# A change to a kernel

A Trainium2 kernel in raw Bass. Each change is traced through the code before it is run; then its result is given, and at the end why.

## The inputs

From the reference program:

~~~python
kernel_name = 'mk_decoder_postln_d1_seqx_r8_5c6ec9'
~~~

The reference program's inputs, by name, type and shape:

~~~text
x: float32 [16, 64, 256]
ctx_1024: float32 [16, 64, 128]
L0_attn_Wq: float32 [256, 256]
L0_attn_Wk: float32 [256, 256]
L0_attn_Wv: float32 [256, 256]
L0_attn_Wo: float32 [256, 256]
L0_attn_Wbeta: float32 [256, 16]
L0_attn_ln_w: float32 [16, 16]
L0_attn_ln_b: float32 [16, 16]
L0_attn_Wg1: float32 [256, 16]
L0_attn_Wg2: float32 [16, 256]
L0_attn_norm_w: float32 [256]
L0_xattn_Wq: float32 [256, 2048]
L0_xattn_Wk: float32 [128, 2048]
L0_xattn_Wv: float32 [128, 2048]
L0_xattn_Wo: float32 [2048, 256]
L0_xattn_gq: float32 [128]
L0_xattn_gk: float32 [128]
L0_ffn_w_gate_up: float32 [1408, 256]
L0_ffn_w_down: float32 [256, 704]
~~~

## The kernel

This version passes the check below. Parts that the changes do not touch are left out, as marked.

~~~python
from contextlib import ExitStack
import concourse.bass as bass
from concourse import mybir
F32 = mybir.dt.float32
BF16 = mybir.dt.bfloat16
ALU = mybir.AluOpType
ACT = mybir.ActivationFunctionType
AX = mybir.AxisListType
P = 128
B, T, D = 16, 64, 256
H, DH, C = 16, 16, 16
NCH = T // C
KT = D // P
XH, XD, CD = 16, 128, 128
FF = 704
NT = B * T // P
CW = KT * B * C
G = KT * B
# ... lines 19 to 24 left out
BANK = 512
# ... lines 26 to 28 left out
def decoder_block(nc, x, ctx_in, Wq, Wk, Wv, Wo, Wbeta, ln_w, ln_b, Wg1, Wg2, norm_w,
                  XWq, XWk, XWv, XWo, gq, gk, w1_in, w2_in, out):
    stack = ExitStack()
    with stack:
# ... lines 33 to 50 left out
        mask_h = place("mask_h", 32)
        tri = place("tri", C)
# ... lines 53 to 75 left out
        xt = place("xt", KT * B * T)
# ... lines 77 to 85 left out
        xn = place("xn", NT * D, over="kq")
        xwk = place("xwk", XH * XD)
        ctxt = place("ctxt", B * T)
# ... lines 89 to 92 left out
        qbR = place("qbR", NCH * CW)
        sgR = place("sgR", NCH * CW)
# ... lines 95 to 98 left out
        kR = place("kR", NCH * CW)
        tmp1 = place("tmp1", NCH * CW, over="ogt")
        wk, wq, wv = (place(n, KT * D) for n in ("wk", "wq", "wv"))
        wbeta = place("wbeta", KT * H)
        wbg = place("wbg", KT * P)
        wg1 = place("wg1", KT * DH)
        wg2 = place("wg2", D)
        bgt = place("bgt", B * T)
        ss = place("ss", NCH * G)
# ... lines 108 to 112 left out
        khR, sq, gwx, xh = (place(n, w) for n, w in (("khR", CW), ("sq", CW), ("gwx", 2 * CW), ("xh", CW)))
        gw, gx = gwx[:, 0:CW], gwx[:, CW:2 * CW]
        dd = place("dd", CW, over="khR")
        uR = place("uR", CW, over="sq")
        us_ = place("us_", CW, over="gwx")
        ub = place("ub", 2 * CW)
        st = place("st", 2 * CW)
        sup = place("sup", CW)
# ... lines 121 to 123 left out
        qhR, osq, oR = (place(n, CW) for n in ("qhR", "osq", "oR"))
        ovs, osd, ors = (place(n, G) for n in ("ovs", "osd", "ors"))
        cursor[0] = max(cursor[0], prelim_end)
        kb = place("kb", 2 * CW)
        wsc = place("wsc", 16)
        winv = place("winv", 16)
        ksq0, ksq1 = (place(n, BANK) for n in ("ksq0", "ksq1"))
        cursor[0] = at_of["ors"] + G
        ksq2 = place("ksq2", BANK)
        assert cursor[0] <= at_of["kb"]
# ... lines 134 to 152 left out
        qsq = place("qsq", 2 * BANK)
# ... lines 154 to 160 left out
        for n, at in enumerate((at_of["pR"], at_of["qbR"], at_of["sgR"], at_of["pR"] + KT * BANK)):
            cursor[0] = at
            xwq.append(place("xwq%d" % n, KT * BANK))
        cursor[0] = at_of["qbR"] + KT * BANK
        us = place("us", FF)
        assert cursor[0] <= at_of["sgR"]
        cursor[0] = at_of["sgR"] + KT * BANK
# ... lines 168 to 171 left out
        ps = stack.enter_context(nc.psum_tensor("ps", [P, 8 * BANK], F32))
        def bank(n, w=BANK, at=0):
            return ps[:, n * BANK + at:n * BANK + at + w]
        kroot = nc.dram_tensor("kroot", [2, B // 2, XH, T], F32).ap()
        kscale = nc.dram_tensor("kscale", [B, XH * T], F32).ap()
        sems = {}
        def sem(name):
            if name not in sems:
                sems[name] = stack.enter_context(nc.semaphore(name))
            return sems[name]
        def groups(ap, w):
            return ap.rearrange("p (g w) -> p g w", w=w)
        def spread(ap, n, w):
            return ap.rearrange("p (g o) -> p g o", o=1).broadcast_to([P, n, w])
        def per_feature(ap):
            return ap.rearrange("p (a o w) -> p a o w", o=1, w=32).broadcast_to([P, KT, B // 2, 32])
        def chunk4(ap):
            return ap.rearrange("p (a b w) -> p a b w", a=KT, w=32)
        def half_feature(ap, h):
            return ap[:, h * 32:(h + 1) * 32].rearrange("p (o w) -> p o w", o=1).broadcast_to([P, B // 2, 32])
        def mask_of(h):
            return mask_h[:, h * C:h * C + 1]
        kq_g = kq[:, :].rearrange("p (g t s) -> p t g s", t=2, s=C)
        EARLY = (slice(0, 2), slice(2, NT))
        def of_tiles(t, w, part):
            n = CW // KT // NT // w
            return t[:, 0:KT * NT * n * w].rearrange("p (a g w) -> p a g w", a=KT, w=w)[:, :, part.start * n:part.stop * n]
        def sums_of(t, part):
            return t[:, 0:G].rearrange("p (a g) -> p a g", a=KT)[:, :, 2 * part.start:2 * part.stop]
        def unit_of(n):
            return n % 2, n // 4 * 2 + n % 4 // 2
        jobs = []
# ... lines 204 to 221 stand in the diff
            job("s1", n, by="act")
        for n in range(4):
            job("w1t", n, by="act")
        for n in range(8):
            job("mvo", n, by="act")
        job("s2", 0, by="act")
        for n in range(2):
            job("w2t", n, by="act")
        index_of = {(k, key): n for n, (k, key, _) in enumerate(jobs)}
        def emptied_by(n):
            by = jobs[n][2]
            return sem("prep_" + by), sum(1 for j in jobs[:n + 1] if j[2] == by)
# ... lines 234 to 244 left out
        def turn_emptied(kind, i, n=0):
            at = turn_of[(kind, i, n)]
            by = turns[at][3]
            return sem("turn_" + by), sum(1 for t in turns[:at + 1] if t[3] == by)
# ... lines 249 to 252 left out
            tps += [("pt", i - 1, 0), ("pt", i - 1, 1)] * prev
            tps += [("qsum", i, 0)] * (cur and i != 1)
            tps += [("xqt", i - 2, 0)] * last2
            tps += [("qsum", i, 1), ("qss", i, 0)] * cur
            tps += [("x1t", i + 1, 0)] * nxt
        tp_of = {t: n for n, t in enumerate(tps)}
        block = stack.enter_context(nc.Block())
        @block.sync
        def _(sp):
            def load(dst, src, name):
                sp.dma_start(dst, src).then_inc(sem("ld_" + name), 16)
            def load_x():
# ... lines 265 to 271 stand in the diff
            load(w1n[:, :].rearrange("p (k n) -> p k n", n=D), w1_in.rearrange("(k p) n -> p k n", p=P), "w1")
            for t, v in ((wR, ln_w.rearrange("h e -> (h e)")), (bR, ln_b.rearrange("h e -> (h e)"))):
                for j in range(4):
                    src = v.rearrange("(o a j w) -> o j a w", o=1, j=4, w=32)[:, j]
                    load(t[32 * j:32 * j + 32, :].rearrange("p (a w) -> p a w", w=32), src.broadcast_to([32, KT, 32]), "vec")
            load(w2n[:, :].rearrange("p (k n) -> p k n", n=FF), w2_in.rearrange("(k p) n -> p k n", p=P), "w2")
            for half in range(2):
                load(ctx2[half * T:(half + 1) * T, :].rearrange("p (b c) -> p b c", c=CD), ctx_in.rearrange("b s c -> s b c"), "ctx")
            load(xwv[:, :], XWv, "xwv")
            load(xwo[:, :].rearrange("p (h n) -> p h n", n=D), XWo.rearrange("(h p) n -> p h n", p=XD), "xwo")
            load(xwk[:, :], XWk, "xwk")
            load(gks[:, 0:1], gk.rearrange("(p o) -> p o", o=1), "gain")
            for k in range(KT):
                load(nwc[:, k:k + 1], norm_w.rearrange("(k p o) -> k p o", p=P, o=1)[k], "nw")
            load(gqs[:, 0:1], gq.rearrange("(p o) -> p o", o=1), "gain")
            load(wo[:, :].rearrange("p (k n) -> p k n", k=KT), Wo.rearrange("(k p) n -> p k n", p=P), "wo")
# ... lines 288 to 295 left out
            def scales_out(half):
                sp.wait_ge(sem("k_inverted"), 1)
                sp.dma_start(kscale[half * B // 2:(half + 1) * B // 2, :].rearrange("b (h t) -> (b h) t", t=T),
# ... lines 299 to 306 left out
            def load_xwq(qn):
                load(xwq[qn][:, :].rearrange("p (k n) -> p k n", k=KT),
                     XWq[:, qn * BANK:(qn + 1) * BANK].rearrange("(k p) n -> p k n", p=P), "xwq%d" % qn)
            sp.wait_ge(sem("mg_done"), 2 * 2)
            load_xwq(0)
            load_x()
# ... lines 313 to 322 left out
            for half in range(2):
                load(ctx2[half * T:(half + 1) * T, :].rearrange("p (b c) -> p b c", c=CD), ctx_in.rearrange("b s c -> s b c"), "ctx")
# ... lines 325 to 336 left out
        @block.tensor
        def _(pe):
            mm = nc.tensor.matmul
            def wait(pair):
                pe.wait_ge(*pair)
            def open_job(kind, *key):
                n = index_of[(kind, key)]
                if n >= 8:
                    wait(emptied_by(n - 8))
                return n % 8
            def done(ins):
# ... lines 348 to 372 stand in the diff
                for k in range(KT):
# ... lines 374 to 385 stand in the diff
                for t in range(8):
# ... lines 387 to 392 stand in the diff
                for t in range(4):
                    h = n * 4 + t
                    last = nc.tensor.transpose(bank(bk, P, t * P), xwv[:, h * XD:(h + 1) * XD], ident[:, :])
                done(last)
            pe.wait_ge(sem("diag_ready"), 1)
            for n in range(3):
                bk = open_job("s1", n)
                w = min(BANK, NW1 * P - n * BANK)
                last = mm(bank(bk, w), ones[:, :], diag[:, n * BANK:n * BANK + w], start=True, stop=True)
                done(last)
            pe.wait_ge(sem("w1q_ready"), 1)
            for n in range(4):
                k, part = n // 2, n % 2
                bk = open_job("w1t", n)
# ... lines 407 to 410 left out
                done(last)
            pe.wait_ge(sem("ld_xwo"), 16)
            wait(emptied_by(index_of[("xwvt", (3,))]))
            for n in range(8):
                bk = open_job("mvo", n)
                for t in range(2):
                    h = n * 2 + t
                    last = mm(bank(bk, D, t * D), xwvt[:, h * CD:(h + 1) * CD], xwo[:, h * D:(h + 1) * D], start=True, stop=True)
                done(last)
            wait(emptied_by(index_of[("s1", (2,))]))
            pe.wait_ge(sem("diag_ready"), 2)
            bk = open_job("s2", 0)
            done(mm(bank(bk, D), ones[:, :], diag[:, 0:D], start=True, stop=True))
            pe.wait_ge(sem("w2q_ready"), 1)
            for n in range(2):
                bk = open_job("w2t", n)
# ... lines 427 to 433 left out
                done(last)
            def warm(bk, n):
                for _ in range(n):
                    mm(bank(bk), ident_b[:, :], w1t[:, 0:BANK], start=True, stop=True)
            def key_sum(n):
# ... lines 439 to 442 left out
                mm(bank(5)[rows, :], onehot[:, at:at + 32], ksq[n % 4][:, :], start=h < 2, stop=h >= XH - 2).then_inc(sem("k_summed"), 1)
            def key_unit(n):
                if n == 0:
                    pe.wait_ge(sem("ld_xwk"), 16)
                if n < NKU:
# ... lines 448 to 450 left out
                    mm(bank(6 + n % 2), xwk[:, h * XD:(h + 1) * XD], ctxt[:, half * BANK:(half + 1) * BANK], start=True, stop=True)\
# ... lines 452 to 455 left out
            def tiles(h):
                for g in range(h * B, (h + 1) * B):
                    for j in range(4):
                        yield g, j, slice(32 * j, 32 * j + 32)
            def scores_ttt(c, h):
# ... lines 461 to 464 left out
                for g, j, part in tiles(h):
                    col = ((c * G + g) * 2 + 1) * C
                    last = mm(ps[part, 4 * BANK + g * C:4 * BANK + (g + 1) * C], kb[part, g * 32:(g + 1) * 32],
                              kq[part, col:col + C], start=True, stop=True)
                last.then_inc(sem("a_done"), 1)
            def state_products(c, h):
                pe.wait_ge(sem("s_ready"), 2 * (c - 1) + h + 1)
                for g, j, part in tiles(h):
                    col = (c * G + g) * 2 * C
                    last = mm(ps[part, g * GW:g * GW + 2 * C], st[part, g * 32:(g + 1) * 32],
                              kq[part, col:col + 2 * C], start=g % (BANK // GW) == 0, stop=False, skip_group_check=True)
                last.then_inc(sem("kh_done"), 1)
            def own_terms(c, h):
# ... lines 478 to 480 left out
                w = C + 32 if c < NCH - 1 else C
                for g, j, part in tiles(h):
                    last = mm(ps[part, g * GW + C:g * GW + C + w], ub[part, g * 32:(g + 1) * 32],
                              ak[part, g * (C + 32):g * (C + 32) + w],
                              start=c == 0 and g % (BANK // GW) == 0, stop=True, skip_group_check=True)
                last.then_inc(sem("mg_done"), 1)
            wait(emptied_by(max(n for n in range(len(jobs)) if n % 8 == 4)))
            scores_ttt(0, 0)
            scores_ttt(0, 1)
            for by in ("act", "dve"):
                pe.wait_ge(sem("prep_" + by), sum(1 for j in jobs if j[2] == by))
# ... lines 492 to 514 left out
            def open_turn(kind, i, n=0):
                at = turn_of[(kind, i, n)]
                if at >= 2:
                    wait(turn_emptied(*turns[at - 2][:3]))
# ... lines 519 to 586 left out
            def attention_out(i, heads):
                for h in heads:
                    if h == 0:
                        wait(turn_emptied("cp", i, 3))
                        open_turn("y", i)
                    last = mm(bank(6 + turn_of[("y", i, 0)] % 2, D), cxp[:, h * P:(h + 1) * P], mvo[:, h * D:(h + 1) * D],
# ... lines 593 to 602 left out
            def gate_up(i, pieces):
                pe.wait_ge(sem("tp_evac"), tp_of[("xqt", i, 0)] + 1)
                for n in pieces:
                    bk = open_turn("gu", i, n)
                    col = (n % 2) * FF + (n // 2) * FP
                    for k in range(KT):
                        last = mm(bank(bk, FP), xqt[:, k * P:(k + 1) * P], w1t[:, k * 2 * FF + col:k * 2 * FF + col + FP],
# ... lines 610 to 619 left out
            def ffn_down(i):
                pe.wait_ge(sem("tp_evac"), tp_of[("hqt", i, 0)] + 1)
                bk = open_turn("down", i)
                for k in range(NK2):
                    w = P if k < NK2 - 1 else FFL
                    last = mm(bank(bk, D), hqt[0:w, k * P:(k + 1) * P], w2t[0:w, k * D:(k + 1) * D], start=k == 0, stop=k == NK2 - 1)
                turn_done(last)
            def ttt_out(i):
                pe.wait_ge(sem("o_feat"), NCH if i < 2 else NCH + 1)
                bk = open_turn("wo", i)
                for k in range(KT):
                    last = mm(bank(bk, D), ogt[:, k * B * T + i * P:k * B * T + (i + 1) * P], wo[:, k * D:(k + 1) * D],
                              start=k == 0, stop=k == KT - 1)
                turn_done(last)
            def x1_transpose(i):
                pe.wait_ge(sem("x1_ready"), i + 1)
                bk = open_tp("x1t", i, 0)
                for k in range(KT):
                    last = nc.tensor.transpose(bank(bk, P, k * P), xn[:, i * D + k * P:i * D + (k + 1) * P], ident[:, :])
# ... lines 639 to 688 left out
                    square_sums(i, 1)
                if last2:
                    gate_up(i - 2, range(2, 4))
                if cur:
                    scores(i, range(8, XH))
                    sums_by_token(i)
                if prev:
                    attention_out(i - 1, range(0, 8))
                if nxt:
                    x1_transpose(i + 1)
                if prev:
                    attention_out(i - 1, range(8, XH))
        @block.scalar
        def _(act):
            A = nc.scalar.activation
            act.wait_ge(sem("wg2_zero"), 1)
            for m in range(H // KT):
                act.dma_start(wg2[m * DH + KT:m * DH + 2 * KT, :], Wg2[m * KT:(m + 1) * KT, :]).then_inc(sem("ld_wg2"), 16)
            def emptied(ins):
                ins.then_inc(sem("prep_act"), 1)
            def job_at(kind, *key):
                n = index_of[(kind, key)]
# ... lines 711 to 719 stand in the diff
                for half in range(2):
                    bk = job_at("q", hh, half)
                    o = kq[:, :].rearrange("p (c a b t s) -> p c a t b s", c=NCH, a=KT, b=B, t=2)
                    for c in range(2):
                        ins = A(o[:, half * 2 + c, hh, 1], bank(bk, CW // 2, c * (CW // 2)).rearrange("p (b s) -> p b s", s=C), ACT.Silu)
                    emptied(ins)
            act.wait_ge(sem("k_sumsq"), 1)
            act.wait_ge(sem("consts"), 2)
            A(sd[:, :], ss[:, :], ACT.Sqrt, bias=eps_t[:, 0:1], scale=1.0).then_inc(sem("k_root"), 1)
            def chunk_halves(t, hh, half):
                return t[:, half * 2 * CW:(half + 1) * 2 * CW].rearrange("p (c a w) -> p c a w", c=2, a=KT)[:, :, hh]
            act.wait_ge(sem("k_sumsq"), 1)
            for half in range(2):
                bk = job_at("beta", half)
                A(bgt[:, half * BANK:(half + 1) * BANK], bank(bk), ACT.Copy).then_inc(sem("bg_copied"), 1)
# ... lines 735 to 748 stand in the diff
            for n in range(3):
                bk = job_at("s1", n)
                w = min(BANK, NW1 * P - n * BANK)
                emptied(A(s1[:, n * BANK:n * BANK + w], bank(bk, w), ACT.Copy))
            for n in range(4):
                bk = job_at("w1t", n)
                k, part = n // 2, n % 2
                lo, hi = (0, 6) if part == 0 else (6, NW1)
                emptied(A(w1t[:, (k * NW1 + lo) * P:(k * NW1 + hi) * P], bank(bk).bitcast(BF16)[:, 0:(hi - lo) * P], ACT.Copy))
            def k_blocks(c):
                if c >= 1:
                    act.wait_ge(sem("a_done"), 2 * c)
                    act.wait_ge(sem("kbr_ready"), c)
                for h in range(2):
                    A(kb[:, :].rearrange("p (g h s) -> p h g s", h=2, s=C)[:, h], kq_g[:, 0, c * G:(c + 1) * G],
                      ACT.Copy, scale=mask_of(h)).then_inc(sem("kb_ready"), 1)
            act.wait_ge(sem("masks"), 2)
            act.wait_ge(sem("k_feat"), 1)
            k_blocks(0)
            for n in range(8):
                bk = job_at("mvo", n)
                emptied(A(mvo[:, n * BANK:(n + 1) * BANK], bank(bk), ACT.Copy))
            bk = job_at("s2", 0)
            emptied(A(s2[:, :], bank(bk, D), ACT.Copy))
            bk = job_at("w2t", 0)
            emptied(A(w2t[:, 0:3 * D], bank(bk).bitcast(BF16)[:, 0:3 * D], ACT.Copy))
            bk = job_at("w2t", 1)
            A(w2t[:, 3 * D:5 * D], bank(bk).bitcast(BF16)[:, 0:2 * D], ACT.Copy)
            emptied(A(w2t[0:FFL, 5 * D:6 * D], bank(bk)[0:FFL, :].bitcast(BF16)[:, 2 * D:3 * D], ACT.Copy))
# ... lines 778 to 780 left out
            for k in range(KT):
                A(wo[:, k * D:(k + 1) * D], wo[:, k * D:(k + 1) * D], ACT.Copy, scale=nwc[:, k:k + 1]).then_inc(sem("wo_scaled"), 1)
            A(gks[:, 1:2], gks[:, 0:1], ACT.Copy, scale=gqs[:, 0:1]).then_inc(sem("gains"), 1)
            act.wait_ge(sem("gains"), 1)
            act.wait_ge(sem("consts"), 2)
            def key_unit(n):
                if n < NKU:
# ... lines 788 to 793 left out
                    A(o, bank(6 + n % 2).rearrange("p (i t) -> p i t", t=P), ACT.Copy, scale=gks[:, 1:2]).then_inc(sem("key_emptied"), 1)
# ... lines 795 to 797 left out
            def root_of(src, dst, ready, n, done):
                act.wait_ge(sem(ready), n)
                A(dst, src, ACT.Sqrt, bias=eps_t[:, 0:1], scale=1.0 / DH).then_inc(sem(done), 1)
            def state_root(c, h):
                own = slice(h * B, (h + 1) * B)
# ... lines 803 to 811 left out
            def last_root(n):
                part = EARLY[n // 2]
                act.wait_ge(sem("last_sums"), n + 1)
                A(sums_of(sdc, part), sums_of(vs, part), ACT.Sqrt, bias=eps_t[:, 0:1], scale=1.0 / DH).then_inc(sem("last_sd"), 1)
# ... lines 816 to 847 left out
            def turn(kind, i, n=0):
                at = turn_of[(kind, i, n)]
# ... lines 850 to 853 left out
            def q_copy(i, qn):
# ... lines 855 to 858 left out
                A(qt[:, qn * BANK:(qn + 1) * BANK], bank(n % 2), ACT.Copy).then_inc(sem("q_copied"), 1)
            def q_square(i, qn):
# ... lines 861 to 864 left out
                A(qsq[:, (n % 2) * BANK:(n % 2 + 1) * BANK], bank(n % 2), ACT.Square).then_inc(sem("q_squared"), 1)
# ... lines 866 to 868 left out
            def tp_out(kind, i, n=0):
                at = tp_of[(kind, i, n)]
                src = bank(2 + at % 2)
                act.wait_ge(sem("tp_done"), at + 1)
                if kind == "qsum":
                    ins = A(qsum[:, n * P:(n + 1) * P], src[:, 0:P], ACT.Copy)
                elif kind == "qss":
                    if i >= 1:
                        act.wait_ge(sem("rq_ready"), i)
                        ins = A(qraw_ss[:, :], src[:, 0:XH], ACT.Copy)
                    else:
                        ins = A(qraw_ss[:, :], src[:, 0:XH], ACT.Sqrt, bias=eps_t[:, 1:2], scale=1.0 / XD)
                elif kind == "pt":
                    ins = A(pt[:, n * BANK:(n + 1) * BANK], src, ACT.Copy)
                elif kind == "xqt":
                    ins = A(xqt[:, :], src.bitcast(BF16)[:, 0:KT * P], ACT.Copy)
                elif kind == "hqt":
                    o = src.bitcast(BF16)
                    A(hqt[:, 0:(NK2 - 1) * P], o[:, 0:(NK2 - 1) * P], ACT.Copy)
                    ins = A(hqt[0:FFL, (NK2 - 1) * P:NK2 * P], o[0:FFL, (NK2 - 1) * P:NK2 * P], ACT.Copy)
                else:
                    if i >= 2:
                        act.wait_ge(sem("q_done"), 4 * (i - 2) + 4)
                    ins = A(x1t[:, (i % 2) * D:(i % 2 + 1) * D], src[:, 0:D], ACT.Copy)
                ins.then_inc(sem("tp_evac"), 1)
            def context_out(i, n):
# ... lines 895 to 899 left out
                freed(A(o, bank(bk).rearrange("p (h q) -> p h q", q=T), ACT.Copy))
# ... lines 901 to 956 left out
        def _(dve):
            V = nc.vector
            steps = [0]
            def step(ins):
                steps[0] += 1
                ins.then_inc(sem("dve_step"), 1)
                dve.wait_ge(sem("dve_step"), steps[0])
            def emptied(ins):
                ins.then_inc(sem("prep_dve"), 1)
            def job_at(kind, *key):
                n = index_of[(kind, key)]
                dve.wait_ge(sem("job_done"), n + 1)
                return n % 8
            ffn_weights = {"w1": (w1n, NW1, D, w1q, slice(0, NW1)), "w2": (w2n, KT, FF, w2q, slice(NW1, NW1 + KT))}
            def weights_scale(name):
                src, n, w, q, at = ffn_weights[name]
                dve.wait_ge(sem("ld_" + name), 16)
                step(V.tensor_reduce(winv[:, at], groups(src[:, 0:n * w], w), AX.X, ALU.max, apply_absolute_value=True))
                step(V.tensor_scalar(wsc[:, at], winv[:, at], 1.0 / 127.0, Q_EPS, ALU.mult, ALU.max))
                V.reciprocal(winv[:, at], wsc[:, at]).then_inc(sem(name + "_scale"), 1)
            def weights_rounded(name):
# ... lines 978 to 983 stand in the diff
                o = wbg[:, k * P:(k + 1) * P].rearrange("p (m r a) -> p m r a", r=DH // KT, a=KT)
                V.tensor_copy(o, wbeta[:, k * H:(k + 1) * H].rearrange("p (a m o) -> p m o a", a=KT, o=1)
# ... lines 986 to 1009 stand in the diff
                for half in range(2):
                    bk = job_at("v", hh, half)
                    emptied(V.transpose(row_major(pR, hh, half), bank(bk).rearrange("p (c w) -> p c w", c=2)))
            dve.wait_ge(sem("k_root"), 1)
            step(V.reciprocal(ss[:, :], sd[:, :]))
            V.tensor_tensor(groups(kR[:, :], DH), groups(kR[:, :], DH), spread(ss[:, :], NCH * G, DH), ALU.mult)\
                .then_inc(sem("k_rows"), 1)
            dve.wait_ge(sem("k_rows"), 1)
            V.transpose(kq_g[:, 0], kR[:, :]).then_inc(sem("k_feat"), 1)
            dve.wait_ge(sem("prep_act"), emptied_by(index_of[("beta", (1,))])[1])
            V.transpose(sgR[:, 0:B * T], tmp1[:, 0:B * T]).then_inc(sem("tmp_free"), 1)
            dve.wait_ge(sem("tmp_free"), 1)
            step(V.tensor_scalar(negeta[:, :].rearrange("p (c a m) -> p c a m", c=NCH, a=KT),
                                 sgR[:, 0:B * T].rearrange("p (c m d) -> p c d m", c=NCH, d=DH)[:, :, 0:KT], -2.0, None, ALU.mult))
            weights_rounded("w1")
            dve.wait_ge(sem("prep_dve"), sum(1 for j in jobs if j[2] == "dve"))
            V.tensor_tensor(pR[:, :], kR[:, :], pR[:, :], ALU.subtract).then_inc(sem("kv_rows"), 1)
            weights_scale("w2")
            dve.wait_ge(sem("prep_act"), emptied_by(index_of[("q", (1, 1))])[1])
            V.transpose(qbR[:, :], kq_g[:, 1]).then_inc(sem("q_rows"), 1)
            dve.wait_ge(sem("prep_act"), emptied_by(index_of[("gate", (1, 1))])[1])
            V.transpose(sgR[:, :], tmp1[:, :]).then_inc(sem("g_rows"), 1)
            weights_rounded("w2")
            ak_g = groups(ak[:, :], C + 32)
            def kb_rows(c):
                dve.wait_ge(sem("kb_ready"), 2 * (c + 1))
                if c == 0:
                    dve.wait_ge(sem("job_done"), index_of[("ctxt", (1,))] + 1)
                if c >= 1:
                    dve.wait_ge(sem("mg_done"), 2 * c)
                V.transpose(ak_g[:, :, C:C + 32], groups(kb[:, :], 32)).then_inc(sem("kbr_ready"), 1)
            def a_masked(c):
                dve.wait_ge(sem("a_done"), 2 * (c + 1))
                m = tri[:, :].rearrange("p (o s) -> p o s", o=1).broadcast_to([P, G, C])
                V.tensor_tensor(ak_g[:, :, 0:C], groups(bank(4), C), m, ALU.mult).then_inc(sem("at_ready"), 1)
            def half_bank(h, lo, hi):
                return ps[:, h * B * GW:(h + 1) * B * GW].rearrange("p (g w) -> p g w", w=GW)[:, :, lo:hi]
            def half_of(t, h, w):
                return groups(t[:, h * B * w:(h + 1) * B * w], w)
            def half(t, h, w=CW // 2):
                return t[:, h * w:(h + 1) * w]
            def state_read(c, h):
                dve.wait_ge(sem("kh_done"), 2 * (c - 1) + h + 1)
                step(V.transpose(half_of(khR, h, C), half_bank(h, 0, C)))
                step(V.tensor_tensor(half(sq, h), half(khR, h), half(khR, h), ALU.mult))
                V.tensor_reduce(half(vs, h, B), groups(half(sq, h), DH), AX.X, ALU.add).then_inc(sem("vs_ready"), 1)
            def chain(c, h):
                at = c * CW + h * CW // 2
                p = pR[:, at:at + CW // 2]
                ne = negeta[:, c * G + h * B:c * G + (h + 1) * B]
                gwx_h = half(gwx, h, CW)
                gw, gx = gwx_h[:, 0:CW // 2], gwx_h[:, CW // 2:CW]
                m12_h = half(m12, h, G)
                m1, m2 = m12_h[:, 0:B], m12_h[:, B:G]
                x, d, u, usw, r, n = half(xh, h), half(dd, h), half(uR, h), half(us_, h), half(rs, h, B), half(rn, h, B)
                if c == 0:
                    dve.wait_ge(sem("kv_rows"), 1)
                    dve.wait_ge(sem("p_rows"), 1)
                    step(V.tensor_reduce(m1, groups(p, DH), AX.X, ALU.add))
                    step(V.tensor_scalar(n, ne, TTT_EPS ** -0.5, None, ALU.mult))
                    step(V.scalar_tensor_tensor(out=groups(d, DH), in0=spread(m1, B, DH), scalar=-1.0 / DH,
                                                in1=groups(p, DH), op0=ALU.mult, op1=ALU.add))
                else:
                    dve.wait_ge(sem("sd_ready"), 2 * (c - 1) + h + 1)
                    step(V.reciprocal(r, half(sdc, h, B)))
                    step(V.tensor_tensor(groups(x, DH), groups(half(khR, h), DH), spread(r, B, DH), ALU.mult))
                    step(V.tensor_tensor(groups(gw, 32), groups(x, 32), half_feature(w2R, h), ALU.mult))
                    dve.wait_ge(sem("p_rows"), c + 1)
                    step(V.tensor_tensor(gw, gw, p, ALU.add))
                    step(V.tensor_tensor(gx, gw, x, ALU.mult))
                    V.tensor_tensor(n, r, ne, ALU.mult)
                    step(V.tensor_reduce(m12_h, groups(gwx_h, DH), AX.X, ALU.add))
                    step(V.scalar_tensor_tensor(out=groups(d, DH), in0=spread(m1, B, DH), scalar=-1.0 / DH,
                                                in1=groups(gw, DH), op0=ALU.mult, op1=ALU.add))
                    step(V.tensor_tensor(groups(gx, DH), groups(x, DH), spread(m2, B, DH), ALU.mult))
                    step(V.scalar_tensor_tensor(out=d, in0=gx, scalar=-1.0 / DH, in1=d, op0=ALU.mult, op1=ALU.add))
                step(V.tensor_tensor(groups(u, DH), groups(d, DH), spread(n, B, DH), ALU.mult))
                V.stream_shuffle(usw, u, [(n + C) % 32 for n in range(32)]).then_inc(sem("u_swapped"), 1)
                if c >= 1:
                    dve.wait_ge(sem("mg_done"), 2 * (c - 1) + h + 1)
                def ub_part(m, odd):
                    o = half(ub, h, CW).rearrange("p (m o h e) -> p o h m e", o=2, h=2, e=DH)[:, odd, m]
                    src = (u if m == odd else usw).rearrange("p (m h e) -> p h m e", h=2, e=DH)[:, m]
# ... lines 1093 to 1098 left out
            def after_own_terms(c, h):
                dve.wait_ge(sem("mg_done"), 2 * c + h + 1)
                V.transpose(half_of(qhR, h, C), half_bank(h, C, 2 * C)).then_inc(sem("qh_read"), 1)
                if c < NCH - 1:
                    own = slice(h * CW, (h + 1) * CW)
                    dve.wait_ge(sem("qh_read"), 2 * c + h + 1)
                    if c == 0:
                        V.transpose(groups(st[:, own], 32), half_bank(h, 2 * C, GW)).then_inc(sem("s_ready"), 1)
                    else:
                        step(V.transpose(groups(sup[:, :], 32), half_bank(h, 2 * C, GW)))
                        V.tensor_tensor(st[:, own], st[:, own], sup[:, :], ALU.add).then_inc(sem("s_ready"), 1)
                        dve.wait_ge(sem("s_ready"), 2 * c + h + 1)
            def output_sums(n):
                dve.wait_ge(sem("o_squared"), n)
                V.tensor_reduce(ovs[:, :], groups(osq[:, :], DH), AX.X, ALU.add).then_inc(sem("ovs_ready"), 1)
# ... lines 1114 to 1117 left out
            def mean_square(x):
                step(V.tensor_tensor(osq[:, :], x, x, ALU.mult))
                V.tensor_reduce(ovs[:, :], groups(osq[:, :], DH), AX.X, ALU.add).then_inc(sem("ovs_ready"), 1)
            def out_normed():
                step(V.tensor_tensor(groups(oR[:, :], DH), groups(qhR[:, :], DH), spread(ors[:, :], G, DH), ALU.mult))
            def out_gated(c):
                own = slice(c * CW, (c + 1) * CW)
                dve.wait_ge(sem("out_terms"), 2 * c + 2)
                step(V.tensor_tensor(oR[:, :], oR[:, :], sgR[:, own], ALU.mult))
                V.tensor_tensor(oR[:, :], oR[:, :], qbR[:, own], ALU.add).then_inc(sem("og_ready"), 1)
                dve.wait_ge(sem("og_ready"), c + 1)
            def out_c(c):
                step(V.tensor_tensor(groups(oR[:, :], DH), groups(oR[:, :], DH), spread(ors[:, :], G, DH), ALU.mult))
                o = ogt[:, :].rearrange("p (a b c s) -> p c a b s", a=KT, b=B, c=NCH)[:, c]
# ... lines 1132 to 1157 left out
            def last_square(src, n):
                part = EARLY[n // 2]
                x = of_tiles(src, DH, part)
                step(V.tensor_tensor(of_tiles(xh, DH, part), x, x, ALU.mult))
                V.tensor_reduce(sums_of(vs, part), of_tiles(xh, DH, part), AX.X, ALU.add).then_inc(sem("last_sums"), 1)
            def last_scale(src, n):
# ... lines 1164 to 1167 left out
                r = r.rearrange("p a (g o) -> p a g o", o=1).broadcast_to([P, KT, r.shape[2], DH])
                step(V.tensor_tensor(of_tiles(sup, DH, part), of_tiles(src, DH, part), r, ALU.mult))
            def last_gate(n):
                part, own = EARLY[n // 2], slice((NCH - 1) * CW, NCH * CW)
# ... lines 1172 to 1174 left out
                step(V.tensor_tensor(o, o, of_tiles(qbR[:, own], 32, part), ALU.add))
            def last_out(n):
                part = EARLY[n // 2]
                o = ogt[:, :].rearrange("p (a b c s) -> p c a b s", a=KT, b=B, c=NCH)[:, NCH - 1, :, 2 * part.start:2 * part.stop]
# ... lines 1179 to 1190 left out
            def turn(kind, i, n=0):
                at = turn_of[(kind, i, n)]
                dve.wait_ge(sem("turn_done"), at + 1)
                return 6 + at % 2
            def freed(ins, kind, i, n=0):
                ins.then_inc(sem("turn_dve"), 1)
                dve.wait_ge(*turn_emptied(kind, i, n))
# ... lines 1198 to 1208 left out
            def quantise(dst, src, scale_to):
                step(V.tensor_reduce(am[:, 0:1], src, AX.X, ALU.max, apply_absolute_value=True))
                step(V.tensor_scalar(scale_to, am[:, 0:1], 1.0 / 127.0, Q_EPS, ALU.mult, ALU.max))
                step(V.reciprocal(inv[:, 0:1], scale_to))
                step(V.tensor_scalar(dst[0], src, inv[:, 0:1], ROUND, ALU.mult, ALU.add))
                return V.tensor_scalar(dst[1], dst[0], ROUND, None, ALU.subtract)
            def sh_of(t):
                return sh[:, 8 * (t % 2):8 * (t % 2) + 1]
            def x3_out(t):
                step(V.scalar_tensor_tensor(out=rr[:, :], in0=yd[:, :], scalar=sh_of(t), in1=x2[:, (t % 3) * D:(t % 3 + 1) * D],
                                            op0=ALU.mult, op1=ALU.add))
                norm_stats(rr[:, :])
                if t >= 2:
# ... lines 1222 to 1228 stand in the diff
                    last_gate(2)
                    last_square(sup, 3)
                    key_scales()
                    last_scale(sup, 3)
                    last_out(2)
                if nxt2:
                    bk = turn("wo", i + 2)
                    freed(V.tensor_tensor(rw[:, :], bank(bk, D), xn[:, (i + 2) * D:(i + 3) * D], ALU.add), "wo", i + 2)
                if last3:
                    bk = turn("down", i - 3)
                    freed(V.tensor_tensor(yd[:, :], bank(bk, D), s2[:, :], ALU.mult), "down", i - 3)
                if last3 and i != NT + 1:
                    x3_out(i - 3)
                if nxt2:
# ... lines 1243 to 1245 left out
                    norm_apply(xn[:, (i + 2) * D:(i + 3) * D], rw[:, :]).then_inc(sem("x1_ready"), 1)
# ... lines 1247 to 1255 left out
                if cur:
                    z = pr[:, (i % 2) * XH * T:(i % 2 + 1) * XH * T]
                    s = ps[:, 4 * BANK:6 * BANK]
# ... lines 1259 to 1264 left out
                    step(V.tensor_reduce(mx[:, :], groups(z, T), AX.X, ALU.max))
                    V.tensor_tensor(groups(z, T), groups(z, T), spread(mx[:, :], XH, T), ALU.subtract).then_inc(sem("s_shifted"), 1)
                    if i == 0:
# ... lines 1268 to 1271 left out
                        V.tensor_tensor(groups(z, T), groups(z, T), spread(rq[:, :], XH, T), ALU.mult).then_inc(sem("z_ready"), 1)
# ... lines 1273 to 1279 left out
                if cur:
                    dve.wait_ge(sem("e_ready"), i + 1)
                    step(V.tensor_reduce(sm[:, :], groups(z, T), AX.X, ALU.add))
                    V.reciprocal(rsm[:, :], sm[:, :]).then_inc(sem("rsm_ready"), 1)
                    if i == 0:
                        dve.wait_ge(sem("rsm_ready"), 1)
                        V.tensor_tensor(groups(z, T), groups(z, T), spread(rsm[:, :], XH, T), ALU.mult).then_inc(sem("p_ready"), 1)
                if prev:
# ... lines 1288 to 1290 left out
                    freed(V.tensor_tensor(rr[:, :], bank(bk, D), xn[:, t * D:(t + 1) * D], ALU.add), "y", t)
# ... lines 1292 to 1297 left out
        def _(pool):
            GP = nc.gpsimd
            steps = [0]
            def step(ins):
                steps[0] += 1
                ins.then_inc(sem("pool_step"), 1)
                pool.wait_ge(sem("pool_step"), steps[0])
            GP.memset(wg2[:, :], 0.0).then_inc(sem("wg2_zero"), 1)
# ... lines 1306 to 1314 left out
            step(GP.memset(kb[:, 0:2 * P], 1.0))
            o = kb[:, 0:P].rearrange("p (j h s) -> p j h s", j=4, h=2)
            step(GP.affine_select(out=o, in_=o, compare_op=ALU.is_ge, fill=0.0, base=0,
                                  pattern=[[-32, 4], [-16, 2], [0, C]], channel_multiplier=1))
            step(GP.affine_select(out=o, in_=o, compare_op=ALU.is_ge, fill=0.0, base=C - 1,
                                  pattern=[[32, 4], [16, 2], [0, C]], channel_multiplier=-1))
            o = kb[:, P:2 * P].rearrange("p (m c) -> p m c", c=C)
            step(GP.affine_select(out=o, in_=o, compare_op=ALU.is_ge, fill=0.0, base=0,
                                  pattern=[[-16, 8], [0, C]], channel_multiplier=1))
            step(GP.affine_select(out=o, in_=o, compare_op=ALU.is_ge, fill=0.0, base=0,
                                  pattern=[[16, 8], [1, C]], channel_multiplier=-1))
            step(GP.memset(onehot[:, :], 0.0))
            GP.memset(onehot[:, 31:32], 1.0).then_inc(sem("mask_parts"), 1)
# ... lines 1328 to 1331 left out
            GP.tensor_tensor(groups(w1n[:, :], D), groups(w1n[:, :], D), spread(winv[:, 0:NW1], NW1, D), ALU.mult)\
                .then_inc(sem("w1_scaled"), 1)
            GP.tensor_tensor(groups(diag[:, :], P), idb.broadcast_to([P, NW1, P]), spread(wsc[:, 0:NW1], NW1, P), ALU.mult)\
                .then_inc(sem("diag_ready"), 1)
            pool.wait_ge(sem("kv_rows"), 1)
            def p_rows(c):
                own = slice(c * CW, (c + 1) * CW)
# ... lines 1339 to 1344 left out
            pool.wait_ge(sem("job_done"), index_of[("s1", (2,))] + 1)
# ... lines 1346 to 1350 left out
            for c in range(NCH):
                own = slice(c * CW, (c + 1) * CW)
                GP.tensor_tensor(chunk4(qbR[:, own]), chunk4(qbR[:, own]), per_feature(bR[:, :]), ALU.add).then_inc(sem("q_bias"), 1)
# ... lines 1354 to 1368 left out
            for i, cur, prev, last2, last3, nxt, nxt2 in pipeline():
# ... lines 1370 to 1380 left out
                if cur and i > 0:
                    pool.wait_ge(sem("rq_ready"), i + 1)
                    pool.wait_ge(sem("s_shifted"), i + 1)
                    GP.tensor_tensor(groups(z, T), groups(z, T), spread(rq[:, :], XH, T), ALU.mult).then_inc(sem("z_ready"), 1)
                    pool.wait_ge(sem("rsm_ready"), i + 1)
                    GP.tensor_tensor(groups(z, T), groups(z, T), spread(rsm[:, :], XH, T), ALU.mult).then_inc(sem("p_ready"), 1)
# ... lines 1387 to 1410 left out
~~~

## The check

Each version is built for the chip and then run in the instruction-level simulator with its race detector on. The run must end, and the outputs must be finite and agree with the reference within bounds. A version can fail by a data race, a semaphore race, a deadlock, NaN or inf, wrong values, a read of memory that it has not written, or a refusal by the build. The simulator fills memory that was never written with NaN and refuses most reads of bytes that still belong to an earlier tile.

## Change 1, to the kernel above

~~~diff
--- before.py
+++ after.py
@@ -204,18 +204,21 @@
         def job(kind, *key, by):
             jobs.append((kind, key, by))
         for n in range(4):
-            job("xt", n, by="act" if n < 2 else "dve")
-        for kind, by in (("k", "dve"), ("q", "act"), ("v", "dve")):
+            job("xt", n, by="act" if n % 2 == 0 else "dve")
+        for half in range(2):
+            for hh in range(KT):
+                job("k", hh, half, by="dve")
+        for kind, by in (("q", "act"), ("v", "dve")):
             for hh in range(KT):
                 for half in range(2):
                     job(kind, hh, half, by=by)
         for half in range(2):
             job("beta", half, by="act")
+        for n in range(2):
+            job("ctxt", n, by="act")
         for hh in range(KT):
             for half in range(2):
                 job("gate", hh, half, by="act")
-        for n in range(2):
-            job("ctxt", n, by="act")
         for n in range(4):
             job("xwvt", n, by="act")
         for n in range(3):
@@ -265,7 +268,7 @@
                 flat = x.rearrange("b t d -> (b t) d")
                 for half in range(2):
                     load(xn[:, half * 4 * D:(half + 1) * 4 * D].rearrange("p (i d) -> p i d", d=D),
-                         flat[half * 512:(half + 1) * 512, :].rearrange("(i p) d -> p i d", p=P), "x")
+                         flat[half * 512:(half + 1) * 512, :].rearrange("(i p) d -> p i d", p=P), "x%d" % half)
             load_x()
             for t, w, name in ((wk, Wk, "wk"), (wq, Wq, "wq"), (wv, Wv, "wv"), (wbeta, Wbeta, "wb"), (wg1, Wg1, "wg")):
                 load(t[:, :].rearrange("p (k n) -> p k n", k=KT), w.rearrange("(k p) n -> p k n", p=P), name)
@@ -348,25 +351,31 @@
                 ins.then_inc(sem("job_done"), 1)
             pe.wait_ge(sem("consts"), 2)
             for n in range(4):
-                kt_, half = n // 2, n % 2
+                half, kt_ = n // 2, n % 2
                 if kt_ == 0:
-                    pe.wait_ge(sem("ld_x"), 32)
+                    pe.wait_ge(sem("ld_x%d" % half), 16)
                 bk = open_job("xt", n)
                 for t in range(4):
                     i = half * 4 + t
                     last = nc.tensor.transpose(bank(bk, P, t * P), xn[:, i * D + kt_ * P:i * D + (kt_ + 1) * P], ident[:, :])
                 done(last)
-            for n in range(4):
-                wait(emptied_by(n))
-            for kind, w in (("k", wk), ("q", wq), ("v", wv)):
+            def projected(kind, w, hh, half):
+                bk = open_job(kind, hh, half)
+                for k in range(KT):
+                    last = mm(bank(bk), w[:, k * D + hh * P:k * D + (hh + 1) * P],
+                              xt[:, k * B * T + half * BANK:k * B * T + (half + 1) * BANK], start=k == 0, stop=k == KT - 1)
+                done(last)
+            pe.wait_ge(sem("ld_wk"), 16)
+            for half in range(2):
+                wait(emptied_by(2 * half))
+                wait(emptied_by(2 * half + 1))
+                for hh in range(KT):
+                    projected("k", wk, hh, half)
+            for kind, w in (("q", wq), ("v", wv)):
                 pe.wait_ge(sem("ld_w" + kind), 16)
                 for hh in range(KT):
                     for half in range(2):
-                        bk = open_job(kind, hh, half)
-                        for k in range(KT):
-                            last = mm(bank(bk), w[:, k * D + hh * P:k * D + (hh + 1) * P],
-                                      xt[:, k * B * T + half * BANK:k * B * T + (half + 1) * BANK], start=k == 0, stop=k == KT - 1)
-                        done(last)
+                        projected(kind, w, hh, half)
             pe.wait_ge(sem("wbg_ready"), 2 * KT)
             for half in range(2):
                 bk = open_job("beta", half)
@@ -374,12 +383,6 @@
                     last = mm(bank(bk), wbg[:, k * P:(k + 1) * P],
                               xt[:, k * B * T + half * BANK:k * B * T + (half + 1) * BANK], start=k == 0, stop=k == KT - 1)
                 done(last)
-            pe.wait_ge(sem("ld_wg2"), 16 * (H // KT))
-            pe.wait_ge(sem("bg_copied"), 2)
-            for hh in range(KT):
-                for half in range(2):
-                    bk = open_job("gate", hh, half)
-                    done(mm(bank(bk), wg2[:, hh * P:(hh + 1) * P], bgt[:, half * BANK:(half + 1) * BANK], start=True, stop=True))
             pe.wait_ge(sem("ld_ctx"), 32)
             for n in range(2):
                 bk = open_job("ctxt", n)
@@ -387,6 +390,12 @@
                     b = n * 8 + t
                     last = nc.tensor.transpose(bank(bk, T, t * T), ctx2[0:T, b * CD:(b + 1) * CD], ident[0:T, 0:T])
                 done(last)
+            pe.wait_ge(sem("ld_wg2"), 16 * (H // KT))
+            pe.wait_ge(sem("bg_copied"), 2)
+            for hh in range(KT):
+                for half in range(2):
+                    bk = open_job("gate", hh, half)
+                    done(mm(bank(bk), wg2[:, hh * P:(hh + 1) * P], bgt[:, half * BANK:(half + 1) * BANK], start=True, stop=True))
             pe.wait_ge(sem("ld_xwv"), 16)
             for n in range(4):
                 bk = open_job("xwvt", n)
@@ -711,9 +720,9 @@
                 act.wait_ge(sem("job_done"), n + 1)
                 return n % 8
             def xt_view(n):
-                k, half = n // 2, n % 2
+                half, k = n // 2, n % 2
                 return xt[:, k * B * T:(k + 1) * B * T].rearrange("p (c b s) -> p b c s", c=NCH, b=B)[:, half * 8:half * 8 + 8]
-            for n in range(2):
+            for n in range(0, 4, 2):
                 bk = job_at("xt", n)
                 emptied(A(xt_view(n), bank(bk).rearrange("p (b c s) -> p b c s", b=8, c=NCH), ACT.Copy))
             for hh in range(KT):
@@ -735,14 +744,14 @@
             for half in range(2):
                 bk = job_at("beta", half)
                 emptied(A(tmp1[:, half * BANK:(half + 1) * BANK], bank(bk), ACT.Sigmoid))
+            for n in range(2):
+                bk = job_at("ctxt", n)
+                emptied(A(ctxt[:, n * BANK:(n + 1) * BANK], bank(bk), ACT.Copy))
             act.wait_ge(sem("tmp_free"), 1)
             for hh in range(KT):
                 for half in range(2):
                     bk = job_at("gate", hh, half)
                     emptied(A(chunk_halves(tmp1, hh, half), bank(bk).rearrange("p (c w) -> p c w", c=2), ACT.Sigmoid))
-            for n in range(2):
-                bk = job_at("ctxt", n)
-                emptied(A(ctxt[:, n * BANK:(n + 1) * BANK], bank(bk), ACT.Copy))
             for n in range(4):
                 bk = job_at("xwvt", n)
                 emptied(A(xwvt[:, n * BANK:(n + 1) * BANK], bank(bk), ACT.Copy))
@@ -978,6 +987,24 @@
                 src, n, w, q, at = ffn_weights[name]
                 dve.wait_ge(sem(name + "_scaled"), 1)
                 V.tensor_scalar(q[:, 0:n * w], src[:, 0:n * w], ROUND, ROUND, ALU.add, ALU.subtract).then_inc(sem(name + "q_ready"), 1)
+            for n in range(1, 4, 2):
+                bk = job_at("xt", n)
+                half, k = n // 2, n % 2
+                o = xt[:, k * B * T:(k + 1) * B * T].rearrange("p (c b s) -> p b c s", c=NCH, b=B)[:, half * 8:half * 8 + 8]
+                emptied(V.tensor_copy(o, bank(bk).rearrange("p (b c s) -> p b c s", b=8, c=NCH)))
+            def row_major(t, hh, half):
+                return t[:, half * 2 * CW:(half + 1) * 2 * CW].rearrange("p (c a w) -> p c a w", c=2, a=KT)[:, :, hh]
+            dve.wait_ge(sem("mask_parts"), 1)
+            V.tensor_reduce(mask_h[:, :], kb[:, 0:P].rearrange("p (j w) -> p w j", w=32), AX.X, ALU.add).then_inc(sem("masks"), 1)
+            V.tensor_reduce(tri[:, :], kb[:, P:2 * P].rearrange("p (j w) -> p w j", w=C), AX.X, ALU.add).then_inc(sem("masks"), 1)
+            for half in range(2):
+                for hh in range(KT):
+                    bk = job_at("k", hh, half)
+                    emptied(V.transpose(row_major(kR, hh, half), bank(bk).rearrange("p (c w) -> p c w", c=2)))
+            nk = sum(1 for j in jobs[:index_of[("k", (1, 1))] + 1] if j[2] == "dve")
+            dve.wait_ge(sem("prep_dve"), nk)
+            step(V.tensor_tensor(tmp1[:, :], kR[:, :], kR[:, :], ALU.mult))
+            V.tensor_reduce(ss[:, :], groups(tmp1[:, :], DH), AX.X, ALU.add).then_inc(sem("k_sumsq"), 1)
             dve.wait_ge(sem("ld_wb"), 16)
             dve.wait_ge(sem("ld_wg"), 16)
             for k in range(KT):
@@ -986,24 +1013,6 @@
                               .broadcast_to([P, H // KT, DH // KT, KT])).then_inc(sem("wbg_ready"), 1)
                 dve.wait_ge(sem("wbg_ready"), 2 * k + 1)
                 V.tensor_copy(o[:, :, 1], wg1[:, k * DH:(k + 1) * DH].rearrange("p (m a) -> p m a", a=KT)).then_inc(sem("wbg_ready"), 1)
-            for n in range(2, 4):
-                bk = job_at("xt", n)
-                k, half = n // 2, n % 2
-                o = xt[:, k * B * T:(k + 1) * B * T].rearrange("p (c b s) -> p b c s", c=NCH, b=B)[:, half * 8:half * 8 + 8]
-                emptied(V.tensor_copy(o, bank(bk).rearrange("p (b c s) -> p b c s", b=8, c=NCH)))
-            def row_major(t, hh, half):
-                return t[:, half * 2 * CW:(half + 1) * 2 * CW].rearrange("p (c a w) -> p c a w", c=2, a=KT)[:, :, hh]
-            dve.wait_ge(sem("mask_parts"), 1)
-            V.tensor_reduce(mask_h[:, :], kb[:, 0:P].rearrange("p (j w) -> p w j", w=32), AX.X, ALU.add).then_inc(sem("masks"), 1)
-            V.tensor_reduce(tri[:, :], kb[:, P:2 * P].rearrange("p (j w) -> p w j", w=C), AX.X, ALU.add).then_inc(sem("masks"), 1)
-            for hh in range(KT):
-                for half in range(2):
-                    bk = job_at("k", hh, half)
-                    emptied(V.transpose(row_major(kR, hh, half), bank(bk).rearrange("p (c w) -> p c w", c=2)))
-            nk = sum(1 for j in jobs[:index_of[("k", (1, 1))] + 1] if j[2] == "dve")
-            dve.wait_ge(sem("prep_dve"), nk)
-            step(V.tensor_tensor(tmp1[:, :], kR[:, :], kR[:, :], ALU.mult))
-            V.tensor_reduce(ss[:, :], groups(tmp1[:, :], DH), AX.X, ALU.add).then_inc(sem("k_sumsq"), 1)
             dve.wait_ge(sem("k_sumsq"), 1)
             weights_scale("w1")
             for hh in range(KT):
@@ -1222,7 +1231,8 @@
                     dve.wait_ge(sem("stored%d" % (t % 2)), 16 * (t // 2))
                 norm_apply(x3[:, (t % 2) * D:(t % 2 + 1) * D], rr[:, :]).then_inc(sem("x3_ready"), 1)
                 dve.wait_ge(sem("x3_ready"), t + 1)
-            dve.wait_ge(sem("ld_x"), 64)
+            dve.wait_ge(sem("ld_x0"), 32)
+            dve.wait_ge(sem("ld_x1"), 32)
             for i, cur, prev, last2, last3, nxt, nxt2 in pipeline():
                 if i == 0:
                     last_scale(qhR, 2)
~~~

### Trace

1. The diff in order.
   - Job table: the `xt` evacuators alternate act/dve, the `k` jobs are listed half-outer, and `ctxt` moves ahead of `gate`.
   - `load_x`: semaphore `ld_x` splits into `ld_x0` and `ld_x1`.
   - PE: the `xt` jobs run half-outer, the joint wait on four evacuations becomes two waits per half, and `projected` replaces the inline body.
   - PE: the `gate` block moves below `ctxt`.
   - ACT: `xt_view` swaps half and k, the loop becomes n = 0, 2, and `ctxt` moves before `tmp_free`.
   - DVE: the `xt` copies become n = 1, 3. These copies, the masks and the k block move before the `wbg` construction, and k is emptied half-outer.
   - DVE pipeline: it waits for `ld_x0` and `ld_x1` at 32.

2. Job numbers. xt is 0-3, and k(0,0), k(1,0), k(0,1), k(1,1) are 4-7. Then q is 8-11, v 12-15, beta 16-17, ctxt 18-19, gate 20-23 and xwvt 24-27. Does each engine serve its jobs in this order? PE issues xt, k by half, q, v, beta, ctxt, gate, xwvt. ACT takes 0, 2, 8-11, 16, 17, 18, 19, 20-23. DVE takes 1, 3, 4-7, then 12-15. The orders match, so the counts from `emptied_by` name the right evacuations.

3. Bank reuse. Job 8 uses bank 0 and waits for job 0, act count 1. Job 9 waits for job 1, dve count 1. Job 12 waits for k job 4, dve count 3. ctxt job 18 uses bank 2 and waits for q job 10. Gate job 20 uses bank 4 and waits for v job 12. xwvt job 24 waits for beta job 16, whose increment sits on the Sigmoid, the second reader. Each bank is emptied before it is rewritten.

4. The x loads. Half 0 fills `xn[:, 0:4*D]`, and PE transposes i = 0..3 after `ld_x0` reaches 16. Half 1 fills i = 4..7 and is guarded by `ld_x1` at 16. The second `load_x()` follows `sp.wait_ge(sem("mg_done"), 2 * 2)`, far behind PE's first waits, and brings each semaphore to 32. The DVE waits of 32 agree. Each wait covers complete DMAs, as the Trainium skill's page "DMA: Bandwidth & Descriptors" requires of the full count of 16.

5. `xn` lies over `kq`. Could an early `q` write spoil x before its transposes? ACT writes `kq` after `job_done` reaches 9, and all four xt jobs precede job 8 on PE. The Trainium skill's TensorE page states that matmuls complete in program order, so those reads are over.

6. What does one xt job write? The destination is `xt[:, k * B * T:(k + 1) * B * T].rearrange("p (c b s) -> p b c s", c=NCH, b=B)[:, half * 8:half * 8 + 8]`. Inside a k block of 1024 columns the address is c*256 + b*16 + s. For n = 0 (half 0, k 0) the job writes b = 0..7 in every c: columns 0-127, 256-383, 512-639 and 768-895. For n = 2 it writes b = 8..15: columns 128-255, 384-511, 640-767 and 896-1023. DVE jobs n = 1 and n = 3 do the same from column 1024 on. In these jobs, half splits the batch.

7. What does `projected("k", wk, 0, 0)` read? The moving operand is `xt[:, k * B * T + half * BANK:k * B * T + (half + 1) * BANK]`. With half 0 and k 0 that is columns 0-511, which is c = 0, 1 over all sixteen b. With k 1 it is columns 1024-1535. The q evacuation confirms the meaning: it indexes chunk `half * 2 + c` and splits 256 columns into b and s with all of B. In a projection, half splits the chunks. Columns 128-255 and 384-511 therefore come from xt job 2, and 1152-1279 and 1408-1535 from job 3.

8. Does PE hold an ordering with jobs 2 and 3 before that read? The trip half = 0 runs `wait(emptied_by(2 * half))` and `wait(emptied_by(2 * half + 1))`. These are `emptied_by(0)`, prep_act at least 1, and `emptied_by(1)`, prep_dve at least 1. Job 2's copy raises prep_act to 2 and job 3's raises prep_dve to 2; those values are first awaited in the trip half = 1, after k(0,0) and k(1,0) are issued. Could `open_job` close it? k has n = 4..7, below 8, so it waits for nothing. `pe.wait_ge(sem("ld_wk"), 16)` waits for a DMA of wk. PE's own transposes for jobs 2 and 3 precede k in its queue, but they write banks 2 and 3; the copies into `xt` are on ACT and DVE.

9. Consequence. ACT's write of columns 128-255 and 384-511 in job 2 and PE's read of the same bytes in k(0,0) have no semaphore between them. The same holds for DVE job 3 and the k = 1 operand. The removed loop `for n in range(4): wait(emptied_by(n))` was what ordered these. The half = 1 trip waits for 2 and 3 and has already waited for 0 and 1, so its reads are covered; q and v follow it. Only the two half-0 k jobs are exposed. If the copies also happen to be late in time, PE meets bytes not yet filled.

10. Moved DVE blocks. The masks still follow `mask_parts`. The square into `tmp1` follows prep_dve `nk` = 6, and ACT's Sigmoid into `tmp1` follows `k_sumsq`. `wbg` is awaited only at beta, after PE's k, q and v; the bank-4 wait of v needs k evacuations, now earlier on DVE than `wbg`. No cycle forms.

11. `kb_rows(0)` waits for `job_done` of ctxt(1), now 20 rather than 24, so gates no longer stand behind it. Its call must follow its definition, below the DVE wait for prep_act at gate(1,1), count 14. The gates are therefore complete. For `ctxt`, PE's full prep waits precede the key units. Its placement against other buffers is in omitted lines.

12. Weighing. Queue order, bank reuse, x semaphores and the moved blocks all hold. The unordered pair in steps 8 and 9 exists on every schedule, whatever the timing of wk. An actual read of unfilled bytes depends on whether wk arrives before the second copies end, so it ranks behind. The forecast is a data race on `xt` between the k projection of half 0 and the copies of xt jobs 2 and 3.

Verdict before the run: it fails with a data race (chance of passing: 3 in 100).

### Result

The version failed with a data race.

~~~text
RaceCondition: Single-core race (core 0)
READ(xt_72) without proper synchronization with prior op WRITE(xt_72) which is Activation instruction #10, but this READ is only synchronized with Activation instructions through #9.
Prior Instruction I-3581 : ACT Activation wait:S[job_done]>=3 out=[dt.float32@xt_72_set+128:[[2048, 128], [16, 8], [256, 4], [1, 16]]] in=[dt.float32@ps_set+1024:[[4096, 128], [1, 512]], 0, 1, 0] func=ActivationFunctionType.Copy  update:S[prep_act]++1
Current Instruction I-297 :  PE Matmult wait:S[prep_dve]>=1 out=[dt.float32@ps_set+2048:[[4096, 128], [1, 512]]] in=[dt.float32@xt_72_set:[[2048, 128], [1, 512]], dt.float32@wk_93_set:[[512, 128], [1, 128]]] start_tensor_calc=True stop_tensor_calc=False tile_size=(128, 128) tile_position=(0, 0) 
~~~

## Trying a fix

Steps 6 to 9 found it. PE's I-297 reads 512 contiguous `xt_72` columns; ACT's I-3581 starts at `xt_72_set+128` and raises `prep_act`, uncounted by the half-0 waits. Splitting k by batch, in operand and `kR` destination, matches those waits and keeps the early start.

~~~diff
--- before.py
+++ after.py
@@ -363,6 +363,9 @@
                 bk = open_job(kind, hh, half)
                 for k in range(KT):
-                    last = mm(bank(bk), w[:, k * D + hh * P:k * D + (hh + 1) * P],
-                              xt[:, k * B * T + half * BANK:k * B * T + (half + 1) * BANK], start=k == 0, stop=k == KT - 1)
+                    o, src = bank(bk), xt[:, k * B * T + half * BANK:k * B * T + (half + 1) * BANK]
+                    if kind == "k":
+                        o = bank(bk).rearrange("p (c w) -> p c w", c=NCH)
+                        src = xt[:, k * B * T:(k + 1) * B * T].rearrange("p (c w) -> p c w", c=NCH)[:, :, half * P:(half + 1) * P]
+                    last = mm(o, w[:, k * D + hh * P:k * D + (hh + 1) * P], src, start=k == 0, stop=k == KT - 1)
                 done(last)
             pe.wait_ge(sem("ld_wk"), 16)
@@ -1001,5 +1004,6 @@
                 for hh in range(KT):
                     bk = job_at("k", hh, half)
-                    emptied(V.transpose(row_major(kR, hh, half), bank(bk).rearrange("p (c w) -> p c w", c=2)))
+                    o = kR[:, :].rearrange("p (c a w) -> p c a w", c=NCH, a=KT)[:, :, hh, half * P:(half + 1) * P]
+                    emptied(V.transpose(o, bank(bk).rearrange("p (c w) -> p c w", c=NCH)))
             nk = sum(1 for j in jobs[:index_of[("k", (1, 1))] + 1] if j[2] == "dve")
             dve.wait_ge(sem("prep_dve"), nk)
~~~

Half 0 of k now reads only the columns of xt jobs 0 and 1, which its waits cover. Each bank holds four chunks of 128 columns, whole 32-column blocks, so the transposes fill the same `kR` places. Job numbers, banks and counts stay. The new risks are the three-dimensional matmul operands and a fault over the earlier `ctxt` write that the first race hid; a pass is more likely. Chance of passing: 80 in 100.

The patched version passed the check.

The pass bears out the cause, and the patch cures it: each half-0 k job now reads only what xt jobs 0 and 1 write, with no wait added. The early half-0 start stays. The price is that half means batches in the k jobs but chunks in q and v, so k needs its own views. Neither hunk was tested alone, and the patched version was not run on a chip.

## Why change 1 failed

The deciding rule is on the Trainium skill's architecture page: engines run in parallel, and only semaphores order their accesses. A wait covers the producers that it counts and whatever is ordered before them; the copies of jobs 2 and 3 are neither for the half-0 waits. Before the change, the loop over `range(4)` waited for all four copies, so it did not matter that copies and projections divide the columns differently.

A chip would be exposed too, since nothing holds the half-0 matmuls until the copies of jobs 2 and 3 land; k could be computed from unfilled bytes. The failing version was not run on one.

The trace in hindsight. The forecast was right. Steps 6 to 8 decided it, and they hold: they set the columns written against the columns read and counted the waits. Job 3 (DVE) against the k = 1 operand is the same fault by the code, though the message does not name it; the patched version's batch-split operand removes it as well. Step 11 left the placement of `ctxt` against other buffers to omitted lines. The pass clears that order in the simulator only.

To carry over. When one joint wait is split into waits per half, compute the columns that each half's producers write and each half's consumer reads. The same word "half" may split batches on one side and time chunks on the other.
